# A change to a kernel

A Trainium2 kernel in Tile. Each change is traced through the code before it is run; then its result is given, and at the end why.

## The kernel

This version passes the check below.

~~~python
from contextlib import ExitStack
import concourse.bass as bass
import concourse.tile as tile
from concourse import mybir
from concourse.masks import make_identity
from concourse._compat import with_exitstack
F32 = mybir.dt.float32
AF = mybir.ActivationFunctionType
ALU = mybir.AluOpType
AX = mybir.AxisListType
P = 128
B = 32
NB = P // B
EPS = 1e-5
NEG_BIG = 1e10
SLOPE = 0.2
TINY = 1e-37
G = 2
STEP = 22.4
class Order:
    def __init__(self):
        self.todo = []
    def at(self, place, fn, *args):
        self.todo.append((place, len(self.todo), fn, args))
    def issue(self):
        for _, _, fn, args in sorted(self.todo, key=lambda t: t[:2]):
            fn(*args)
@with_exitstack
def gat_then_hypergraph_kernel(
    ctx: ExitStack,
    tc: tile.TileContext,
    x: bass.AP,
    adj: bass.AP,
    w0: bass.AP,
    b0: bass.AP,
    a_self: bass.AP,
    a_neigh: bass.AP,
    w1t: bass.AP,
    b1: bass.AP,
    gamma: bass.AP,
    beta: bass.AP,
    w2t: bass.AP,
    b2: bass.AP,
    out: bass.AP,
):
    nc = tc.nc
    N, C, F = x.shape
    H, _, U = w0.shape
    DH = w1t.shape[1]
    KF = F // P
    KH = DH // P
    HB = H // 2
    FB = HB * U
    QH = H // 4
    E = 2 * HB
    U1 = U + 1
    const = ctx.enter_context(tc.tile_pool(name="const", bufs=1))
    io = ctx.enter_context(tc.tile_pool(name="io", bufs=8))
    wk = ctx.enter_context(tc.tile_pool(name="wk", bufs=2))
    dr = ctx.enter_context(tc.tile_pool(name="dr", bufs=2, space=bass.MemoryType.DRAM))
    gp = ctx.enter_context(tc.tile_pool(name="gp", bufs=2))
    sm = ctx.enter_context(tc.tile_pool(name="sm", bufs=4))
    ps = ctx.enter_context(tc.tile_pool(name="ps", bufs=4, space=bass.MemoryType.PSUM))
    pa = ctx.enter_context(tc.tile_pool(name="pa", bufs=1, space=bass.MemoryType.PSUM))
    ctx.enter_context(tc.manual_schedule())
    def psum(name):
        return ps.tile([P, 512], F32, tag="ps", name=name)
    def psum4(name):
        return pa.tile([P, 4, 512], F32, tag="pa", name=name)
    ident = const.tile([P, P], F32, name="ident")
    make_identity(nc, ident)
    neghalf = const.tile([P, 1], F32, name="neghalf")
    nc.gpsimd.memset(neghalf, -0.5)
    S = [dict() for _ in range(N)]
    SP = [dict() for _ in range(N // G)]
    def load_x(n):
        S[n]["xt"] = io.tile([P, F], F32, tag="xt", name=f"xt_{n}")
        nc.sync.dma_start(S[n]["xt"], x[n])
    def load_adj(g):
        s = SP[g]
        s["at"] = gp.tile([P, G, P], F32, tag="at", name=f"at_{g}")
        nc.sync.dma_start(s["at"], adj[g * G : (g + 1) * G].rearrange("n c e -> c n e"))
        s["w"] = gp.tile([P, G, P], F32, tag="w", name=f"w_{g}")
        nc.sync.dma_start(s["w"], adj[g * G : (g + 1) * G, 0, :].partition_broadcast(P))
    load_x(0)
    load_adj(0)
    w0_sb = const.tile([P, KF, 2, FB + E], F32, name="w0_sb")
    w1_sb = const.tile([P, KF, DH], F32, name="w1_sb")
    w2_sb = const.tile([P, KH, F], F32, name="w2_sb")
    a_bc = []
    for s, a in enumerate((a_self, a_neigh)):
        t = wk.tile([P, H, U], F32, tag="h1", name=f"a_bc_{s}")
        nc.gpsimd.dma_start(
            t.rearrange("p h u -> p (h u)"),
            a.rearrange("h u -> (h u)").partition_broadcast(P),
        )
        a_bc.append(t)
    for k in range(KF):
        for b in range(2):
            nc.sync.dma_start(
                w0_sb[:, k, b, 0:FB].rearrange("p (h u) -> p h u", h=HB),
                w0[b * HB : (b + 1) * HB, k * P : (k + 1) * P, :].rearrange(
                    "h p u -> p h u"
                ),
            )
    load_x(1)
    b0_bc = const.tile([P, F], F32, name="b0_bc")
    nc.gpsimd.dma_start(b0_bc, b0.rearrange("h u -> (h u)").partition_broadcast(P))
    b1_bc = const.tile([P, DH], F32, name="b1_bc")
    nc.gpsimd.dma_start(b1_bc, b1.partition_broadcast(P))
    b2_bc = const.tile([P, F], F32, name="b2_bc")
    nc.gpsimd.dma_start(b2_bc, b2.partition_broadcast(P))
    gam = const.tile([P, KH], F32, name="gam")
    bet = const.tile([P, KH], F32, name="bet")
    def load_more():
        nc.sync.dma_start(w1_sb, w1t.rearrange("(k p) h -> p k h", p=P))
        nc.sync.dma_start(bet, beta.rearrange("(k p) -> p k", p=P))
        nc.sync.dma_start(gam, gamma.rearrange("(k p) -> p k", p=P))
        nc.sync.dma_start(w2_sb, w2t.rearrange("(k p) o -> p k o", p=P))
    bw_bc = const.tile([P, F], F32, name="bw_bc")
    def score_weights():
        for s in range(2):
            for k in range(KF):
                for b in range(2):
                    prod = wk.tile([P, HB, U], F32, tag="v", name=f"prod_{s}_{k}_{b}")
                    nc.vector.tensor_tensor(
                        prod,
                        w0_sb[:, k, b, 0:FB].rearrange("p (h u) -> p h u", h=HB),
                        a_bc[s][:, b * HB : (b + 1) * HB, :],
                        ALU.mult,
                    )
                    nc.vector.tensor_reduce(
                        w0_sb[:, k, b, FB + s * HB : FB + (s + 1) * HB],
                        prod,
                        AX.X,
                        ALU.add,
                    )
    EW = P + QH
    pads = []
    for i in range(2):
        pad = const.tile([P, 2 * EW], F32, name=f"pad_{i}")
        nc.vector.memset(pad, 0.0)
        nc.vector.memset(
            pad[:, 0:P].rearrange("p (q y) -> p q y", y=32)[:, :, QH : 2 * QH], 1.0
        )
        nc.vector.memset(
            pad[:, P : 2 * P].rearrange("p (q y) -> p q y", y=32)[:, :, 0:QH], 1.0
        )
        pads.append(pad)
    dh = const.tile([P, QH], F32, name="dh")
    iq = ident.rearrange("p (q y) -> p q y", y=32)
    for j in range(QH):
        nc.vector.tensor_reduce(
            dh[:, j : j + 1], iq[:, :, j : 2 * QH : QH], AX.XY, ALU.add
        )
    diag = const.tile([P, QH, P], F32, name="diag")
    nc.vector.tensor_copy(diag, dh.unsqueeze(2).to_broadcast([P, QH, P]))
    NF = 3
    feats = []
    for i in range(NF):
        t = const.tile([P, H, U1], F32, name=f"feats_{i}")
        nc.gpsimd.memset(t[:, :, U : U + 1], 1.0)
        feats.append(t)
    def second_weights():
        bw_ps = psum("bw_ps")
        for k in range(KH):
            nc.tensor.matmul(
                bw_ps,
                bet[:, k : k + 1].to_broadcast([P, P]),
                w2_sb[:, k],
                start=(k == 0),
                stop=(k == KH - 1),
            )
        nc.vector.tensor_copy(bw_bc, bw_ps)
        for k in range(KH):
            nc.vector.tensor_scalar(
                w2_sb[:, k], w2_sb[:, k], gam[:, k : k + 1], None, ALU.mult
            )
        mean_w = const.tile([P, P], F32, name="mean_w")
        nc.vector.memset(mean_w, 1.0 / DH)
        cm_ps = psum("cm_ps")
        for k in range(KH):
            nc.tensor.matmul(
                cm_ps, mean_w, w2_sb[:, k], start=(k == 0), stop=(k == KH - 1)
            )
        for k in range(KH):
            nc.vector.tensor_tensor(w2_sb[:, k], w2_sb[:, k], cm_ps, ALU.subtract)
    def norm_stats(n, key, pieces):
        st = sm.tile([P, len(pieces), 6], F32, tag="st", name=f"st_{key}{n}")
        for j, piece in enumerate(pieces):
            nc.vector.bn_stats(st[:, j, :], piece)
        S[n]["st" + key] = st
    def norm_rstd(n, key):
        mv = sm.tile([P, 2], F32, tag="mv", name=f"mv_{key}{n}")
        nc.vector.bn_aggr(mv, S[n].pop("st" + key))
        ve = sm.tile([P, 1], F32, tag="ve", name=f"ve_{key}{n}")
        nc.gpsimd.tensor_scalar(ve, mv[:, 1:2], EPS, None, ALU.add)
        rstd = sm.tile([P, 1], F32, tag="rstd" + key, name=f"rstd_{key}{n}")
        nc.gpsimd.tensor_tensor(rstd, ve, neghalf, ALU.pow)
        S[n]["mv" + key], S[n]["rstd" + key] = mv, rstd
    def norm_relu(n, key, out, xt):
        mv, rstd = S[n].pop("mv" + key), S[n].pop("rstd" + key)
        nmr = sm.tile([P, 1], F32, tag="nmr" + key, name=f"nmr_{key}{n}")
        nc.gpsimd.tensor_scalar(nmr, mv[:, 0:1], -1.0, rstd, ALU.mult, ALU.mult)
        nc.scalar.activation(out, xt, AF.Relu, bias=nmr, scale=rstd)
    def send(n, key, rows, k):
        d = dr.tile([P, NB, k * B], F32, tag=key + "d", name=f"{key}d_{n}")
        S[n][key + "d"] = d
        nc.sync.dma_start(d, rows.rearrange("p b k y -> p b (k y)"))
    def fetch(n, key, k):
        d = S[n].pop(key + "d")
        m = wk.tile([P, NB, k * B], F32, tag=key + "m", name=f"{key}m_{n}")
        S[n][key + "m"] = m
        for b in range(NB):
            nc.sync.dma_start(
                m[b * B : (b + 1) * B], d[:, b, :].rearrange("(a x) r -> x a r", x=B)
            )
    def turn(n, key, k, tag):
        S[n][tag] = wk.tile([P, k, P], F32, tag=tag, name=f"{tag}_{n}")
        nc.vector.transpose(
            S[n][tag].rearrange("p k (a x) -> p k a x", x=B),
            S[n].pop(key + "m").rearrange("p a (k y) -> p k a y", y=B),
        )
    def adj_masks(g):
        s = SP[g]
        s["neg"] = gp.tile([P, G, P], F32, tag="neg", name=f"neg_{g}")
        nc.gpsimd.tensor_scalar(s["neg"], s["at"], 1.0, NEG_BIG, ALU.subtract, ALU.mult)
        s["hm"] = gp.tile([P, G, P], F32, tag="hm", name=f"hm_{g}")
        nc.vector.tensor_scalar(s["hm"], s["at"], 0.0, None, ALU.not_equal)
        hw = gp.tile([P, G, P], F32, tag="hw", name=f"hw_{g}")
        nc.vector.tensor_tensor(hw, s["hm"], s.pop("w"), ALU.mult)
        deg = sm.tile([P, G], F32, tag="deg", name=f"deg_{g}")
        nc.vector.tensor_reduce(deg, hw, AX.X, ALU.add)
        pos = sm.tile([P, G], F32, tag="pos", name=f"pos_{g}")
        nc.vector.tensor_scalar(pos, deg, 0.0, None, ALU.is_gt)
        nc.vector.tensor_scalar(deg, deg, TINY, None, ALU.max)
        nc.vector.reciprocal(deg, deg)
        s["dn"] = gp.tile([P, G], F32, tag="dn", name=f"dn_{g}", bufs=4)
        nc.vector.tensor_tensor(s["dn"], deg, pos, ALU.mult)
    def adj_turn(g):
        s = SP[g]
        s["a_ps"] = psum(f"a_{g}")
        hm = s.pop("hm")
        for i in range(G):
            nc.tensor.transpose(s["a_ps"][:, i * P : (i + 1) * P], hm[:, i, :], ident)
    def adj_weigh(g):
        s = SP[g]
        a_v = s.pop("a_ps")[:, : G * P].rearrange("p (g c) -> p g c", g=G)
        s["hmT"] = gp.tile([P, G, P], F32, tag="hmT", name=f"hmT_{g}")
        nc.scalar.copy(s["hmT"], a_v)
        be = sm.tile([P, G], F32, tag="be", name=f"be_{g}")
        nc.vector.tensor_reduce(be, s["hmT"], AX.X, ALU.add)
        nc.vector.tensor_scalar(be, be, 1.0, None, ALU.max)
        nc.vector.reciprocal(be, be)
        s["hmb"] = gp.tile([P, G, P], F32, tag="hmb", name=f"hmb_{g}")
        for i in range(G):
            nc.vector.tensor_scalar(
                s["hmb"][:, i, :], s["hmT"][:, i, :], be[:, i : i + 1], None, ALU.mult
            )
    def adj_square(g):
        s = SP[g]
        s["k_ps"] = psum(f"k_{g}")
        hmT, hmb = s.pop("hmT"), s.pop("hmb")
        for i in range(G):
            nc.tensor.matmul(
                s["k_ps"][:, i * P : (i + 1) * P],
                hmT[:, i, :],
                hmb[:, i, :],
                start=True,
                stop=True,
            )
    def adj_keep(g):
        s = SP[g]
        s["kk"] = gp.tile([P, G, P], F32, tag="kk", name=f"kk_{g}", bufs=4)
        nc.scalar.copy(
            s["kk"].rearrange("p g c -> p (g c)"), s.pop("k_ps")[:, : G * P]
        )
    def relu_x(n):
        s = S[n]
        s["xn"] = wk.tile([P, NB, KF, B], F32, tag="xn", name=f"xn_{n}")
        norm_relu(
            n,
            "a",
            s["xn"].rearrange("p b k y -> p k b y"),
            s["xt"].rearrange("p (k b y) -> p k b y", k=KF, y=B),
        )
    def features(n):
        s = S[n]
        s["f"] = psum4(f"f_{n}")
        hT = s.pop("hT")
        for k in range(KF):
            for b in range(2):
                nc.tensor.matmul(
                    s["f"][:, b, 0 : FB + E],
                    hT[:, k, :],
                    w0_sb[:, k, b, :],
                    start=(k == 0),
                    stop=(k == KF - 1),
                )
    def keep_features(n):
        s = S[n]
        f = s.pop("f")
        pad = pads[n % 2]
        for t in range(2):
            nc.vector.tensor_copy(
                pad[:, t * EW : t * EW + P]
                .rearrange("p (b q y) -> p b q y", b=2, y=32)[:, :, :, 0:QH],
                f[:, 0:2, FB + t * HB : FB + (t + 1) * HB].rearrange(
                    "p b (q j) -> p b q j", j=QH
                ),
            )
        nc.vector.tensor_tensor(
            feats[n % NF].rearrange("p (b h) u -> p b h u", b=2)[:, :, :, 0:U],
            f[:, 0:2, 0:FB].rearrange("p b (h u) -> p b h u", u=U),
            b0_bc.rearrange("p (b h u) -> p b h u", b=2, u=U),
            ALU.add,
        )
    def turn_e(n):
        s = S[n]
        s["eT"] = psum(f"eT_{n}")
        pad = pads[n % 2]
        for t in range(2):
            nc.tensor.transpose(
                s["eT"][:, t * P : (t + 1) * P], pad[:, t * P : (t + 1) * P], ident
            )
    def keep_e(n):
        s = S[n]
        eT = s.pop("eT")
        s["lt"] = wk.tile([P, P], F32, tag="lt", name=f"lt_{n}")
        nc.scalar.copy(s["lt"], eT[:, 0:P])
        s["rt"] = wk.tile([P, QH, P], F32, tag="rt", name=f"rt_{n}")
        nc.vector.tensor_tensor(
            s["rt"], diag, eT[:, P : 2 * P].unsqueeze(1).to_broadcast([P, QH, P]), ALU.mult
        )
    def scores(n):
        s = S[n]
        s["d"] = psum4(f"d_{n}")
        lt, rt = s.pop("lt"), s.pop("rt")
        for q in range(4):
            rows = slice(32 * q, 32 * q + 2 * QH)
            nc.tensor.matmul(
                s["d"][:, q, 0 : QH * P],
                lt[rows, :],
                rt[rows].rearrange("k h j -> k (h j)"),
                start=True,
                stop=True,
            )
    def leaky(n):
        s = S[n]
        d = s.pop("d")[:, :, 0 : QH * P]
        s["sc"] = wk.tile([P, H, P], F32, tag="sc", name=f"sc_{n}")
        part = s["sc"].rearrange("p (q h) j -> p q (h j)", q=4)
        nc.scalar.mul(part, d, SLOPE)
        s["dp"] = d, part
    def leaky_max(n):
        d, part = S[n].pop("dp")
        nc.vector.tensor_tensor(part, d, part, ALU.max)
    def mask(n):
        s = S[n]
        neg = SP[n // G]["neg"][:, n % G : n % G + 1, :]
        nc.gpsimd.tensor_tensor(s["sc"], s["sc"], neg.to_broadcast([P, H, P]), ALU.add)
    def row_max(n):
        s = S[n]
        s["nmx"] = sm.tile([P, H], F32, tag="nmx", name=f"nmx_{n}")
        nc.vector.tensor_reduce(s["nmx"], s["sc"], AX.X, ALU.max, negate=True)
    def exps(n):
        s = S[n]
        nmx, sc = s.pop("nmx"), s.pop("sc")
        s["pp"] = wk.tile([P, NB, H, B], F32, tag="pp", name=f"pp_{n}")
        for h in range(H):
            nc.scalar.activation(
                s["pp"][:, :, h, :],
                sc[:, h, :].rearrange("p (b y) -> p b y", y=B),
                AF.Exp,
                bias=nmx[:, h : h + 1],
            )
    def attend(n):
        s = S[n]
        s["av"] = psum4(f"av_{n}")
        pT = s.pop("pT")
        for h in range(H):
            b, j = divmod(h, HB)
            nc.tensor.matmul(
                s["av"][:, b, j * U1 : (j + 1) * U1],
                pT[:, h, :],
                feats[n % NF][:, h, :],
                start=True,
                stop=True,
            )
    def add_attention(n):
        s = S[n]
        av = s.pop("av")[:, 0:2, 0 : HB * U1].rearrange("p b (h u) -> p b h u", u=U1)
        rsum = sm.tile([P, 2, HB], F32, tag="rsum", name=f"rsum_{n}")
        nc.vector.reciprocal(rsum, av[:, :, :, U])
        o = wk.tile([P, 2, HB, U], F32, tag="o", name=f"o_{n}")
        for b in range(2):
            nc.vector.scalar_tensor_tensor(
                o[:, b],
                av[:, b, :, 0:U],
                0.0,
                rsum[:, b, :].unsqueeze(2).to_broadcast([P, HB, U]),
                ALU.max,
                ALU.mult,
            )
        nc.gpsimd.tensor_tensor(
            s["xt"], s["xt"], o.rearrange("p b h u -> p (b h u)"), ALU.add
        )
    def relu_h(n):
        s = S[n]
        s["h1"] = wk.tile([P, F], F32, tag="h1", name=f"h1_{n}")
        norm_relu(n, "b", s["h1"], s["xt"])
    def first_conv(n):
        s = S[n]
        s["z"] = psum(f"z_{n}")
        for k in range(KF):
            nc.tensor.matmul(
                s["z"][:, k * P : (k + 1) * P],
                s["h1"][:, k * P : (k + 1) * P],
                SP[n // G]["kk"][:, n % G, :],
                start=True,
                stop=True,
            )
    def keep_z(n):
        s = S[n]
        s["zT"] = wk.tile([P, KF, P], F32, tag="zT", name=f"zT_{n}")
        nc.scalar.copy(s["zT"].rearrange("p k c -> p (k c)"), s.pop("z"))
    def residual(n):
        s = S[n]
        nc.gpsimd.tensor_tensor(s["xt"], s["xt"], s["h1"], ALU.add)
        nc.gpsimd.tensor_tensor(s["xt"], s["xt"], b2_bc, ALU.add)
    def hidden(n, q, part):
        s = S[n]
        if part == 0:
            s[f"u{q}"] = psum(f"u_{n}_{q}")
        for k in range(part * KF // 2, (part + 1) * KF // 2):
            nc.tensor.matmul(
                s[f"u{q}"],
                s["zT"][:, k, :],
                w1_sb[:, k, q * 512 : (q + 1) * 512],
                start=(k == 0),
                stop=(k == KF - 1),
            )
    def keep_hidden(n, q):
        s = S[n]
        cols = slice(q * 512, (q + 1) * 512)
        if q == 0:
            s["r"] = wk.tile([P, NB, KH, B], F32, tag="r", name=f"r_{n}")
        a = wk.tile([P, 512], F32, tag="a", name=f"a_{n}_{q}")
        nc.vector.scalar_tensor_tensor(
            a,
            s.pop(f"u{q}"),
            SP[n // G]["dn"][:, n % G : n % G + 1],
            b1_bc[:, cols],
            ALU.mult,
            ALU.add,
        )
        nc.scalar.activation(
            s["r"][:, :, q * 4 : (q + 1) * 4, :].rearrange("p b k y -> p k b y"),
            a.rearrange("p (k b y) -> p k b y", k=4, y=B),
            AF.Relu,
        )
    def outward(n, ks):
        s = S[n]
        if 0 in ks:
            s["vp"] = psum(f"v_{n}")
        for k in ks:
            nc.tensor.matmul(
                s["vp"],
                s["rT"][:, k, :],
                w2_sb[:, k, :],
                start=(k == 0),
                stop=(k == KH - 1),
            )
    def keep_v(n):
        s = S[n]
        s["v"] = wk.tile([P, F], F32, tag="v", name=f"v_{n}")
        s.pop("mvc")
        nc.vector.scalar_tensor_tensor(
            s["v"], s.pop("vp"), s.pop("rstdc"), bw_bc, ALU.mult, ALU.add
        )
    def second_conv(n):
        s = S[n]
        s["y"] = psum(f"y_{n}")
        nc.tensor.matmul(
            s["y"], SP[n // G]["kk"][:, n % G, :], s.pop("v"), start=True, stop=True
        )
    def finish(n):
        s = S[n]
        nc.vector.scalar_tensor_tensor(
            s["xt"],
            s.pop("y"),
            SP[n // G]["dn"][:, n % G : n % G + 1],
            s["xt"],
            ALU.mult,
            ALU.add,
        )
        nc.sync.dma_start(out[n], s.pop("xt"))
    order = Order()
    order.at(-15.5, score_weights)
    order.at(-14, load_more)
    order.at(1.5 * STEP, second_weights)
    for n in range(N):
        t = n * STEP
        if n % G == 0:
            g = n // G
            if g:
                order.at(t - 48, load_adj, g)
            order.at(t - 19.2, adj_masks, g)
            order.at(t - STEP + 11.6, adj_turn, g)
            order.at(t - STEP + 12.0, adj_weigh, g)
            order.at(t + 11.6, adj_square, g)
            order.at(t + 12.1, adj_keep, g)
        if n > 1:
            order.at(t - 34, load_x, n)
        order.at(t - 22, lambda n: norm_stats(n, "a", [S[n]["xt"]]), n)
        order.at(t - 21.5, norm_rstd, n, "a")
        order.at(t - 15.3, relu_x, n)
        order.at(t - 14.3, lambda n: send(n, "x", S[n].pop("xn"), KF), n)
        order.at(t - 11.3, lambda n: fetch(n, "x", KF), n)
        order.at(t - 4.6, lambda n: turn(n, "x", KF, "hT"), n)
        order.at(t, features, n)
        order.at(t + 3.6, keep_features, n)
        order.at(t + 6.2, turn_e, n)
        order.at(t + 6.5, keep_e, n)
        order.at(t + 8.2, scores, n)
        order.at(t + 8.9, leaky, n)
        order.at(t + 10.0, leaky_max, n)
        order.at(t + 11.3, mask, n)
        order.at(t + 13.7, row_max, n)
        order.at(t + 15.0, exps, n)
        order.at(t + 17.7, lambda n: send(n, "p", S[n].pop("pp"), H), n)
        order.at(t + 20.9, lambda n: fetch(n, "p", H), n)
        t += STEP
        order.at(t + 5, lambda n: turn(n, "p", H, "pT"), n)
        order.at(t + 15, attend, n)
        order.at(t + 16.7, add_attention, n)
        order.at(t + 19.4, lambda n: norm_stats(n, "b", [S[n]["xt"]]), n)
        order.at(t + 20.2, norm_rstd, n, "b")
        order.at(t + 21.3, relu_h, n)
        t += STEP
        order.at(t - 0.2, residual, n)
        order.at(t + 3.6, first_conv, n)
        order.at(t + 4.5, keep_z, n)
        order.at(t + 6.4, hidden, n, 0, 0)
        order.at(t + 8.8, hidden, n, 0, 1)
        order.at(t + 10.5, keep_hidden, n, 0)
        order.at(t + 12.0, hidden, n, 1, 0)
        order.at(t + 13.5, hidden, n, 1, 1)
        order.at(t + 15.1, keep_hidden, n, 1)
        order.at(t + 18.4, lambda n: send(n, "r", S[n]["r"], KH), n)
        order.at(
            t + 17.1,
            lambda n: norm_stats(
                n,
                "c",
                [
                    S[n]["r"][:, q * 2 : (q + 1) * 2].rearrange("p b k y -> p (b k y)")
                    for q in range(2)
                ],
            ),
            n,
        )
        order.at(t + 18, norm_rstd, n, "c")
        order.at(t + 21.8, lambda n: fetch(n, "r", KH), n)
        t += STEP
        order.at(t + 8.2, lambda n: turn(n, "r", KH, "rT"), n)
        order.at(t + 17, outward, n, range(6))
        t += STEP
        order.at(t + 4.4, outward, n, range(6, KH))
        order.at(t + 7.2, keep_v, n)
        order.at(t + 11.0, second_conv, n)
        order.at(t + 12.0, finish, n)
    order.issue()
def kernel(**inputs):
    import numpy as np
    import concourse.bacc as bacc
    from concourse.bass_utils import run_bass_kernel_spmd
    nc = bacc.Bacc("TRN2", target_bir_lowering=False, num_devices=1)
    given = [
        ("x", inputs["x"]),
        ("adj", inputs["adj"]),
        ("w0", inputs["L0_gnn_W"]),
        ("b0", inputs["L0_gnn_b"]),
        ("a_self", inputs["L0_gnn_a_self"]),
        ("a_neigh", inputs["L0_gnn_a_neigh"]),
        ("w1t", np.asarray(inputs["L1_gnn_W1"]).T),
        ("b1", inputs["L1_gnn_b1"]),
        ("gamma", inputs["L1_gnn_gamma"]),
        ("beta", inputs["L1_gnn_beta"]),
        ("w2t", np.asarray(inputs["L1_gnn_W2"]).T),
        ("b2", inputs["L1_gnn_b2"]),
    ]
    arrays, args = {}, []
    for name, a in given:
        a = np.ascontiguousarray(a)
        arrays[f"in_{name}"] = a
        args.append(
            nc.dram_tensor(
                f"in_{name}", a.shape, mybir.dt.from_np(a.dtype), kind="ExternalInput"
            ).ap()
        )
    out = nc.dram_tensor("out_0", arrays["in_x"].shape, F32, kind="ExternalOutput").ap()
    with tile.TileContext(nc) as tc:
        gat_then_hypergraph_kernel(tc, *args, out)
    r = run_bass_kernel_spmd(nc, [arrays], core_ids=[0])
    return r.results[0]["out_0"]
~~~

## The check

Each version is built for the chip and then run in the instruction-level simulator with its race detector on. The run must end, and the outputs must be finite and agree with the reference within bounds. A version can fail by a data race, a semaphore race, a deadlock, NaN or inf, wrong values, a read of memory that it has not written, or a refusal by the build. The simulator fills memory that was never written with NaN and refuses most reads of bytes that still belong to an earlier tile. Tile gives a tile its slot at its first write; tiles of one tag take their slots in the order in which the code first writes them, while other ready work may be reordered; a deadlock over slots is found when the kernel is built.

## Change 1, to the kernel above

~~~diff
--- before.py
+++ after.py
@@ -17,6 +17,9 @@
 TINY = 1e-37
 G = 2
 STEP = 22.4
+FILL = 11.0
+LEAD = 5 * (STEP - FILL)
+IO = 12
 class Order:
     def __init__(self):
         self.todo = []
@@ -55,7 +58,7 @@
     E = 2 * HB
     U1 = U + 1
     const = ctx.enter_context(tc.tile_pool(name="const", bufs=1))
-    io = ctx.enter_context(tc.tile_pool(name="io", bufs=8))
+    io = ctx.enter_context(tc.tile_pool(name="io", bufs=IO))
     wk = ctx.enter_context(tc.tile_pool(name="wk", bufs=2))
     dr = ctx.enter_context(tc.tile_pool(name="dr", bufs=2, space=bass.MemoryType.DRAM))
     gp = ctx.enter_context(tc.tile_pool(name="gp", bufs=2))
@@ -83,19 +86,24 @@
         s["w"] = gp.tile([P, G, P], F32, tag="w", name=f"w_{g}")
         nc.sync.dma_start(s["w"], adj[g * G : (g + 1) * G, 0, :].partition_broadcast(P))
     load_x(0)
+    ROWS = (a_self, a_neigh, b0, b1, b2)
+    rows = const.tile([1, 4 * F + DH], F32, name="rows")
+    gb = const.tile([2 * KH, P], F32, name="gb")
+    at_row = 0
+    row_of = []
+    for v in ROWS:
+        flat = v.rearrange("h u -> (h u)") if len(v.shape) == 2 else v
+        width = flat.shape[0]
+        nc.scalar.dma_start(rows[:, at_row : at_row + width], flat.unsqueeze(0))
+        row_of.append(at_row)
+        at_row += width
+    nc.scalar.dma_start(gb[0:KH], gamma.rearrange("(k p) -> k p", p=P))
+    nc.scalar.dma_start(gb[KH : 2 * KH], beta.rearrange("(k p) -> k p", p=P))
     load_adj(0)
     w0_sb = const.tile([P, KF, 2, FB + E], F32, name="w0_sb")
     w1_sb = const.tile([P, KF, DH], F32, name="w1_sb")
     w2_sb = const.tile([P, KH, F], F32, name="w2_sb")
-    a_bc = []
-    for s, a in enumerate((a_self, a_neigh)):
-        t = wk.tile([P, H, U], F32, tag="h1", name=f"a_bc_{s}")
-        nc.gpsimd.dma_start(
-            t.rearrange("p h u -> p (h u)"),
-            a.rearrange("h u -> (h u)").partition_broadcast(P),
-        )
-        a_bc.append(t)
-    for k in range(KF):
+    def load_w0(k):
         for b in range(2):
             nc.sync.dma_start(
                 w0_sb[:, k, b, 0:FB].rearrange("p (h u) -> p h u", h=HB),
@@ -103,38 +111,51 @@
                     "h p u -> p h u"
                 ),
             )
-    load_x(1)
+    def load_w1():
+        nc.sync.dma_start(w1_sb, w1t.rearrange("(k p) h -> p k h", p=P))
+    def load_w2():
+        nc.sync.dma_start(w2_sb, w2t.rearrange("(k p) o -> p k o", p=P))
+    ones = const.tile([1, P], F32, name="ones")
+    nc.vector.memset(ones, 1.0)
     b0_bc = const.tile([P, F], F32, name="b0_bc")
-    nc.gpsimd.dma_start(b0_bc, b0.rearrange("h u -> (h u)").partition_broadcast(P))
     b1_bc = const.tile([P, DH], F32, name="b1_bc")
-    nc.gpsimd.dma_start(b1_bc, b1.partition_broadcast(P))
     b2_bc = const.tile([P, F], F32, name="b2_bc")
-    nc.gpsimd.dma_start(b2_bc, b2.partition_broadcast(P))
-    gam = const.tile([P, KH], F32, name="gam")
-    bet = const.tile([P, KH], F32, name="bet")
-    def load_more():
-        nc.sync.dma_start(w1_sb, w1t.rearrange("(k p) h -> p k h", p=P))
-        nc.sync.dma_start(bet, beta.rearrange("(k p) -> p k", p=P))
-        nc.sync.dma_start(gam, gamma.rearrange("(k p) -> p k", p=P))
-        nc.sync.dma_start(w2_sb, w2t.rearrange("(k p) o -> p k o", p=P))
     bw_bc = const.tile([P, F], F32, name="bw_bc")
-    def score_weights():
-        for s in range(2):
-            for k in range(KF):
-                for b in range(2):
-                    prod = wk.tile([P, HB, U], F32, tag="v", name=f"prod_{s}_{k}_{b}")
-                    nc.vector.tensor_tensor(
-                        prod,
-                        w0_sb[:, k, b, 0:FB].rearrange("p (h u) -> p h u", h=HB),
-                        a_bc[s][:, b * HB : (b + 1) * HB, :],
-                        ALU.mult,
-                    )
-                    nc.vector.tensor_reduce(
-                        w0_sb[:, k, b, FB + s * HB : FB + (s + 1) * HB],
-                        prod,
-                        AX.X,
-                        ALU.add,
-                    )
+    gbT = const.tile([P, 2 * KH], F32, name="gbT")
+    gmean = const.tile([P, KH], F32, name="gmean")
+    a_bc = [psum(f"a_bc_{t}") for t in range(2)]
+    an_bc = wk.tile([P, F], F32, tag="h1", name="an_bc")
+    def spread(out, at):
+        nc.tensor.matmul(out, ones, rows[:, at : at + F], start=True, stop=True)
+    def score_rows():
+        for t in range(2):
+            spread(a_bc[t], row_of[t])
+        nc.scalar.copy(an_bc, a_bc[1])
+    def score_weights(k):
+        for t in range(2):
+            prod = wk.tile([P, 2, FB], F32, tag=("v", "zT")[t], name=f"prod_{t}_{k}")
+            (nc.vector, nc.gpsimd)[t].tensor_tensor(
+                prod,
+                w0_sb[:, k, :, 0:FB],
+                (a_bc[0], an_bc)[t].rearrange("p (b c) -> p b c", b=2),
+                ALU.mult,
+            )
+            nc.vector.tensor_reduce(
+                w0_sb[:, k, :, FB + t * HB : FB + (t + 1) * HB],
+                prod.rearrange("p b (h u) -> p b h u", u=U),
+                AX.X,
+                ALU.add,
+            )
+    def bias_rows(i, out):
+        for q in range(out.shape[1] // F):
+            t = psum(f"bias_{i}_{q}")
+            spread(t, row_of[i] + q * F)
+            nc.scalar.copy(out[:, q * F : (q + 1) * F], t)
+    def turn_gb():
+        t = psum("gb_ps")
+        nc.tensor.transpose(t[:, 0 : 2 * KH], gb, ident[0 : 2 * KH, 0 : 2 * KH])
+        nc.vector.tensor_copy(gbT, t[:, 0 : 2 * KH])
+        nc.vector.tensor_scalar(gmean, gbT[:, 0:KH], 1.0 / DH, None, ALU.mult)
     EW = P + QH
     pads = []
     for i in range(2):
@@ -161,30 +182,25 @@
         t = const.tile([P, H, U1], F32, name=f"feats_{i}")
         nc.gpsimd.memset(t[:, :, U : U + 1], 1.0)
         feats.append(t)
-    def second_weights():
-        bw_ps = psum("bw_ps")
-        for k in range(KH):
+    sw = {}
+    def second_rows(key, ks):
+        if 0 in ks:
+            sw[key] = psum(f"{key}_ps")
+        col = gbT[:, KH : 2 * KH] if key == "bw" else gmean
+        for k in ks:
             nc.tensor.matmul(
-                bw_ps,
-                bet[:, k : k + 1].to_broadcast([P, P]),
+                sw[key],
+                col[:, k : k + 1].to_broadcast([P, P]),
                 w2_sb[:, k],
                 start=(k == 0),
                 stop=(k == KH - 1),
             )
-        nc.vector.tensor_copy(bw_bc, bw_ps)
+    def second_weights():
+        nc.scalar.copy(bw_bc, sw["bw"])
         for k in range(KH):
-            nc.vector.tensor_scalar(
-                w2_sb[:, k], w2_sb[:, k], gam[:, k : k + 1], None, ALU.mult
-            )
-        mean_w = const.tile([P, P], F32, name="mean_w")
-        nc.vector.memset(mean_w, 1.0 / DH)
-        cm_ps = psum("cm_ps")
-        for k in range(KH):
-            nc.tensor.matmul(
-                cm_ps, mean_w, w2_sb[:, k], start=(k == 0), stop=(k == KH - 1)
-            )
-        for k in range(KH):
-            nc.vector.tensor_tensor(w2_sb[:, k], w2_sb[:, k], cm_ps, ALU.subtract)
+            nc.vector.scalar_tensor_tensor(
+                w2_sb[:, k], w2_sb[:, k], gbT[:, k : k + 1], sw["cm"], ALU.mult, ALU.subtract
+            )
     def norm_stats(n, key, pieces):
         st = sm.tile([P, len(pieces), 6], F32, tag="st", name=f"st_{key}{n}")
         for j, piece in enumerate(pieces):
@@ -227,8 +243,8 @@
         nc.gpsimd.tensor_scalar(s["neg"], s["at"], 1.0, NEG_BIG, ALU.subtract, ALU.mult)
         s["hm"] = gp.tile([P, G, P], F32, tag="hm", name=f"hm_{g}")
         nc.vector.tensor_scalar(s["hm"], s["at"], 0.0, None, ALU.not_equal)
-        hw = gp.tile([P, G, P], F32, tag="hw", name=f"hw_{g}")
-        nc.vector.tensor_tensor(hw, s["hm"], s.pop("w"), ALU.mult)
+        hw = s.pop("w")
+        nc.vector.tensor_tensor(hw, s["hm"], hw, ALU.mult)
         deg = sm.tile([P, G], F32, tag="deg", name=f"deg_{g}")
         nc.vector.tensor_reduce(deg, hw, AX.X, ALU.add)
         pos = sm.tile([P, G], F32, tag="pos", name=f"pos_{g}")
@@ -496,21 +512,33 @@
         )
         nc.sync.dma_start(out[n], s.pop("xt"))
     order = Order()
-    order.at(-15.5, score_weights)
-    order.at(-14, load_more)
-    order.at(1.5 * STEP, second_weights)
+    order.at(-30, score_rows)
+    for k in range(KF):
+        order.at(-40 + k, load_w0, k)
+        order.at(-12 + k, score_weights, k)
+    order.at(-12, bias_rows, 2, b0_bc)
+    order.at(-11.5, turn_gb)
+    order.at(-6, load_w1)
+    order.at(9.5, bias_rows, 3, b1_bc)
+    order.at(9.6, bias_rows, 4, b2_bc)
+    order.at(9.7, load_w2)
+    order.at(30.1, second_rows, "bw", range(4))
+    order.at(34.1, second_rows, "bw", range(4, KH))
+    order.at(38.1, second_rows, "cm", range(4))
+    order.at(42.1, second_rows, "cm", range(4, KH))
+    order.at(46, second_weights)
     for n in range(N):
-        t = n * STEP
+        t = max(n * FILL, n * STEP - LEAD)
         if n % G == 0:
             g = n // G
             if g:
                 order.at(t - 48, load_adj, g)
             order.at(t - 19.2, adj_masks, g)
-            order.at(t - STEP + 11.6, adj_turn, g)
-            order.at(t - STEP + 12.0, adj_weigh, g)
+            order.at(t - 10.8, adj_turn, g)
+            order.at(t - 10.4, adj_weigh, g)
             order.at(t + 11.6, adj_square, g)
             order.at(t + 12.1, adj_keep, g)
-        if n > 1:
+        if n > 0:
             order.at(t - 34, load_x, n)
         order.at(t - 22, lambda n: norm_stats(n, "a", [S[n]["xt"]]), n)
         order.at(t - 21.5, norm_rstd, n, "a")
@@ -528,10 +556,10 @@
         order.at(t + 11.3, mask, n)
         order.at(t + 13.7, row_max, n)
         order.at(t + 15.0, exps, n)
-        order.at(t + 17.7, lambda n: send(n, "p", S[n].pop("pp"), H), n)
-        order.at(t + 20.9, lambda n: fetch(n, "p", H), n)
+        order.at(t + 18.3, lambda n: send(n, "p", S[n].pop("pp"), H), n)
+        order.at(t + 21.2, lambda n: fetch(n, "p", H), n)
         t += STEP
-        order.at(t + 5, lambda n: turn(n, "p", H, "pT"), n)
+        order.at(t + 8.4, lambda n: turn(n, "p", H, "pT"), n)
         order.at(t + 15, attend, n)
         order.at(t + 16.7, add_attention, n)
         order.at(t + 19.4, lambda n: norm_stats(n, "b", [S[n]["xt"]]), n)
@@ -546,8 +574,8 @@
         order.at(t + 10.5, keep_hidden, n, 0)
         order.at(t + 12.0, hidden, n, 1, 0)
         order.at(t + 13.5, hidden, n, 1, 1)
-        order.at(t + 15.1, keep_hidden, n, 1)
-        order.at(t + 18.4, lambda n: send(n, "r", S[n]["r"], KH), n)
+        order.at(t + 14.9, keep_hidden, n, 1)
+        order.at(t + 16.9, lambda n: send(n, "r", S[n]["r"], KH), n)
         order.at(
             t + 17.1,
             lambda n: norm_stats(
@@ -561,9 +589,9 @@
             n,
         )
         order.at(t + 18, norm_rstd, n, "c")
-        order.at(t + 21.8, lambda n: fetch(n, "r", KH), n)
+        order.at(t + 19.6, lambda n: fetch(n, "r", KH), n)
         t += STEP
-        order.at(t + 8.2, lambda n: turn(n, "r", KH, "rT"), n)
+        order.at(t + 5.2, lambda n: turn(n, "r", KH, "rT"), n)
         order.at(t + 17, outward, n, range(6))
         t += STEP
         order.at(t + 4.4, outward, n, range(6, KH))
~~~

### Trace

1. Hunks in order.
   - New constants: `FILL = 11.0`, `LEAD = 57`, `IO = 12`. Pool `io` grows from 8 to 12 slots.
   - The broadcast DMAs of a, b0, b1 and b2 become one-partition `rows`. Gamma and beta become `gb`.
   - `load_w0`, `load_w1` and `load_w2` split the loads, and `load_x(1)` moves into the order.
   - `a_bc` becomes two tiles of tag `ps`, `an_bc` takes tag `h1`, and `prod` takes tags `v` and `zT`.
   - `bias_rows` and `turn_gb` are new. `second_rows` holds `sw["bw"]` and `sw["cm"]` in PSUM.
   - `second_weights` is fused, and `hw` now overwrites `w`.
   - The start of each image becomes `t = max(n * FILL, n * STEP - LEAD)`. Places of send, fetch and turn shift.
   - `NF = 3` and the `feats` list stay as they were.

2. Shapes. `F = 512` follows from `z` filling a [P, 512] tile and from `psum` widths. The hidden code uses q = 0, 1 with 512 columns, so DH = 1024, KF = 4 and KH = 8. H and U are not printed; H = 8 and U = 64 fit every tile and are used below. N is not printed.

3. Do the new setup operands hold?
   - `spread` multiplies `ones` [1,128] by `rows[:, at:at+512]` [1,512], which gives one bank of 512 fp32. Both start at partition 0.
   - `rows` is 4·512 + 1024 = 3072 wide, and the five loads fill 512+512+512+1024+512 = 3072. Offsets are 0, 512, 1024, 1536 and 2560; `bias_rows` 2, 3, 4 name b0, b1, b2 correctly, with one, two and one pieces.
   - `turn_gb` transposes [16,128] with a 16×16 identity. Columns 0..7 are gamma and 8..15 are beta, as `col` takes them.

4. Is an engine given an illegal PSUM operand? GpSimd gets `(a_bc[0], an_bc)[1]`, the SBUF copy, and `w0_sb`, so no PSUM. VectorE reads `a_bc[0]` as its only PSUM input. In `second_weights` VectorE's only PSUM input is `sw["cm"]`. These are allowed by the PSUM page of the Trainium skill, which permits one PSUM tensor input and none on GpSimd.

5. Is the algebra of `second_weights` kept? Before, cm = sum over k of (gamma·w2)/DH. Now `gmean` = gamma/DH multiplies the unscaled `w2_sb`, which is the same sum. The bw sum uses beta with unscaled w2, as before. Both are finished by place 42.1, before the overwrite at 46, and `outward(0)` first reads w2 at 67.2+17 = 84.2.

6. Are score columns ready? `load_w0` runs at -40..-37, `score_rows` at -30, `score_weights` at -12..-9, and `features(0)` at 0. Each `prod` is [P,2,256], 2048 bytes, equal to the `v` and `zT` slots. `hw = s.pop("w")` is an elementwise in-place multiply at equal offsets on VectorE, with the reduction after it.

7. SBUF bytes per partition under these shapes: const 74784, io 12·2048 = 24576, wk 2·46592 = 93184, gp 12288 + 4096 + 128 = 16512, sm about 1792. The sum is 210848, against about 208 KiB. It fits, by about 2 KiB.

8. Image starts: n=0..5 give 0, 11, 22, 33, 44, 55; n=6 gives 77.4; n=7 gives 99.8; n=8 gives 122.2. Two-slot tags with one tile per image need a life under 22. `rT` lives from t+72.4 to t+94.0, and `rT` of n+2 is written at t+94.4, so it just fits. `pm` lives from 21.2 to 30.8, `pT` from 30.8 to 37.4, and `zT` from 49.3 to 58.3. All fit.

9. PSUM. The single `pa` slot takes f at phases 0..3.6, av at 37.4..39.1 (4.4..6.1 modulo 11), and d at 8.2..10.0. No overlap. In `ps`, bw is live over 30.1..46 and cm over 38.1..46; the others in that window, `k_1`, `a_2` and `eT_3`, are brief. Later, two `vp` tiles and one `u0` overlap at 95.2, below four. At -10.8 `a_0` is the fifth tile while `a_bc_0` is live until -9, but `a_bc_1` was released by the copy at -30, and slots come from the free pool.

10. Grouped tags. `neg_0` is last read by `mask(1)` at 22.3 and `neg_2` is written at 24.8, so it closes. `kk_4` is written at 134.3, after `second_conv(1)` at 111.6. For `dn` with `bufs=4`, `dn_4` is written in `adj_masks(4)` at 122.2-19.2 = 103.0, while `finish(1)`, which reads `dn_0`, stands at 11+89.6+12 = 112.6, both on VectorE. If N exceeds 8 and VectorE keeps the traced order exactly, the first waits for a release behind it. If ready work may pass, `finish(1)` runs first and the slot frees. Neither N nor what `manual_schedule` enforces is printed, so this is only a possible deadlock.

11. Explicit buffers that Tile does not rotate: `pads[n % 2]` and `feats[n % NF]`.
    - The pads are written at t+3.6 and read at t+6.2, and the next use is t+25.6. Closed.
    - `feats[n % 3]` is written by `keep_features` at t+3.6 and read by `attend` after one `t += STEP`, at t+22.4+15 = t+37.4.
    - Does image n+3 write it earlier? In the old code it came at t+67.2+3.6 = t+70.8. Now `keep_features(3)` stands at 33+3.6 = 36.6 and `attend(0)` at 37.4.
    - `Order.issue` sorts by place, so the overwrite of `feats[0]` is traced first. The tile is one const tile, so the tracker sees write(0), write(3), read(0) and orders the read after write(3).

12. Following it further: `attend(0)` multiplies image 0's weights by image 3's features. Image 1 has `keep_features(4)` at 47.6 against `attend(1)` at 48.4, wrong again. Image 2 has 58.6 against 59.4, wrong. Image 3 has `keep_features(6)` at 81.0 against `attend(3)` at 70.4, right. The ones column is untouched, so row sums stay sound and the results are finite. Accesses are ordered and written, so no race and no stale-tile read arises.

13. Weighing. The feature overwrite follows from printed numbers whenever N is above 3, on every schedule, since dependencies follow the traced order. The `dn` slot order could stop the build first, but depends on unprinted N and on scheduler strictness. The forecast is finite wrong outputs for images 0, 1 and 2, with a build-time deadlock as the main alternative.

Verdict before the run: it gives wrong values (chance of passing: 3 in 100).

### Result

The version deadlocked.

~~~text
DeadlockException: Deadlock detected!
Tile dn_4_1280 (needed by I-1281, InstTensorTensor from kernel.py::255) is waiting for a slot of tag 'dn' of pool 'gp' (bufs=4); all of that tag's slots are held by dn_0_171, dn_1_285, dn_2_447, dn_3_780.
If the tiles on a line above must be live at the same time, raise bufs= for their tag or give some of them another tag.
  line 631, in kernel: with tile.TileContext(nc) as tc:
~~~

## Trying a fix

Step 10 found it: `dn_4` is needed at 103.0 while `finish(1)`, reader of `dn_0`, stands at 112.6, with four slots. The tag needs a fifth. Steps 11 and 12 name the second fault, three `feats` overwritten early; `IO` is lowered to pay for the fourth.

~~~diff
--- before.py
+++ after.py
@@ -20,5 +20,5 @@
 FILL = 11.0
 LEAD = 5 * (STEP - FILL)
-IO = 12
+IO = 10
 class Order:
     def __init__(self):
@@ -177,5 +177,5 @@
     diag = const.tile([P, QH, P], F32, name="diag")
     nc.vector.tensor_copy(diag, dh.unsqueeze(2).to_broadcast([P, QH, P]))
-    NF = 3
+    NF = 4
     feats = []
     for i in range(NF):
@@ -252,5 +252,5 @@
         nc.vector.tensor_scalar(deg, deg, TINY, None, ALU.max)
         nc.vector.reciprocal(deg, deg)
-        s["dn"] = gp.tile([P, G], F32, tag="dn", name=f"dn_{g}", bufs=4)
+        s["dn"] = gp.tile([P, G], F32, tag="dn", name=f"dn_{g}", bufs=5)
         nc.vector.tensor_tensor(s["dn"], deg, pos, ALU.mult)
     def adj_turn(g):
~~~

`dn_5` comes at 147.8, after 112.6. With four `feats`, `keep_features(4)` at 47.6 follows `attend(0)` at 37.4. Under step 2's shapes the patch adds 2080 + 32 bytes and frees 4096, so the total falls. `xt_10` loads at 133.0, after `finish(0)` at 101.6. Tag `ps` peaks at four near 106.2 and 128.6, exactly its count, and `rT` closes by 0.4; these tight fits are the main risk. Chance of passing: 86 in 100.

The patched version passed the check.

The run confirms that five `dn` slots end the deadlock and that the outputs agree with the reference; it was not run on a chip. The patch cures the fault for the check and also mends `NF`, though no run tested a hunk alone. It gives up two of the four `io` slots that the change added. By step 7's total, `IO = 12` would have brought the sum to 212960. With each pad of 1040 bytes rounded up to 1056, the sum reaches 212992, more than the about 212,800 that a kernel can use, so some cut was needed. Tag `ps` also holds four tiles near 134.2: `v_4`, `y_3`, `k_4` and `u_6_1`.

## Why change 1 failed

A tile waits until a slot of its tag is free, as the message states. Where the traced order is kept, a write that reuses a slot must stand, on its own engine, behind the last read of the tile that holds it and behind any instruction that this read needs. Here `keep_v(1)` at 107.8, which `finish(1)` needs, also stands behind the write, on the same VectorE. That the scheduler let neither pass is inferred from the message; no printed text defines `manual_schedule`.

Before the change `dn_4` came at 160.0 and `finish(1)` at 124.0, so four slots were enough.

The rule for `feats` is different: a const buffer has no slot to wait for, so the traced order alone decides which image's features `attend` reads. The old spacing of 22.4 kept three buffers apart.

On a chip. The build stops while the instructions are being ordered, so no program exists and nothing reaches a chip.

The trace in hindsight. Step 10 had the exact pair of places but called it "only a possible deadlock", leaving open both N and whether ready work might pass. Step 13 ranked it below the feature overwrite. The printed `manual_schedule` call and the hand-sorted `Order` pointed to traced order, and more than one VectorE instruction would have had to pass. `IO = 12` hinted at more than eight images; the message's `dn_4` confirms that.

Step 7's sum is 32 bytes short: it rounds `dn` up to 32 bytes but takes both pads at 1040. The const sum is then 74816 and the total 210880, which still fits.

Step 13 rightly said that the slot order could stop the build first, before any wrong value could be seen; its fault was the low weight it gave to that outcome.

The second fault, in steps 11 and 12, recounts correctly: `keep_features(3)` at 36.6 precedes `attend(0)` at 37.4 with `NF = 3`. No run shows it, since the build stopped. The patched version does not have it, because `NF = 4` moves the next write of `feats[0]` to 47.6.

To carry over. When a change tightens the start times of a hand-ordered pipeline, compare for each tag the place of the write that reuses a slot with the last read of the tile holding it. If the write comes first under `manual_schedule`, and that read, or an instruction that it needs, stands behind the write on the write's engine, forecast a build deadlock ahead of any wrong values.
